# A change to a kernel

A Trainium2 kernel in raw Bass. Each change is traced through the code before it is run; then its result is given, and at the end why.

## The inputs

From the reference program:

~~~python
kernel_name = 'mk_vit_tower_postln_d1_tok_img1024_r4_734a75'
~~~

The reference program's inputs, by name, type and shape:

~~~text
x: float32 [32, 3, 96, 96]
L0_tok_W: float32 [256, 768]
L0_tok_b: float32 [256]
L0_tok_cls_token: float32 [1, 1, 256]
L0_tok_pos_embedding: float32 [1, 37, 256]
L0_attn_Wp: float32 [256, 40]
L0_attn_bp: float32 [40]
L0_attn_Wv: float32 [256, 256]
L0_attn_Wo: float32 [256, 256]
L0_ffn_ln_gamma: float32 [256]
L0_ffn_ln_beta: float32 [256]
L0_ffn_fc1_q: int32 [256, 1024]
L0_ffn_fc1_scales: float32 [2, 1024]
L0_ffn_fc1_bias: float32 [1024]
L0_ffn_fc2_q: int32 [1024, 256]
L0_ffn_fc2_scales: float32 [8, 256]
L0_ffn_fc2_bias: float32 [256]
~~~

## The kernel

This version passes the check below.

~~~python
from contextlib import ExitStack
import concourse.bass as bass
from concourse import mybir
ALU = mybir.AluOpType
ACT = mybir.ActivationFunctionType
F32 = mybir.dt.float32
BF16 = mybir.dt.bfloat16
I32 = mybir.dt.int32
EPS = 1e-5
MASKED = -16384.0
ZERO_POINT = 128.0
def vit_block(nc, x, tok_W, tok_b, cls_token, pos, Wp, bp, Wv, Wo, ln_gamma, ln_beta,
              fc1_q, fc1_scales, fc1_bias, fc2_q, fc2_scales, fc2_bias, out):
    B, C, IMG, _ = x.shape
    D, PATCH_DIM = tok_W.shape
    T = pos.shape[1]
    NP = T - 1
    PATCH = 16
    GRID = IMG // PATCH
    KT = PATCH_DIM // 128
    E2 = D // 128
    HALF = B // 2
    HR = HALF * GRID
    HD = Wp.shape[1]
    H = 8
    DEPTH = HD // H
    DH = D // H
    HQ = 128 // 32
    HG = H // HQ
    NTOK = B * T
    IT = 3
    R = IT * T
    TILES = -(-B // IT)
    CI = 8
    CHUNKS = B // CI
    CP = CI * NP
    F = fc1_q.shape[1]
    FB = F // 128
    FQ = FB // 2
    G1, G2 = fc1_scales.shape[0], fc2_scales.shape[0]
    PARTS = 3
    FIRST = NTOK % 128
    OUTS = 1 + NTOK // 128
    PAIR = 2 * 128
    OUT_AT = {1: 0, 2: 1, 3: 2, 4: 3, 5: 4, 7: 5, 8: 6, 9: 7, 10: 8}
    TURN_AT = {2: 0, 3: 1, 4: 2, 5: 3, 6: 4, 8: 5, 9: 6, 10: 7, 11: 8}
    HIDDEN_AT = {3: 0, 5: 1, 8: 2, 10: 3}
    SECOND_HALF_AT = {5: 1, 8: 3, 10: 5}
    BOTH_HALVES_AT = {4: 0, 6: 2, 9: 4, 11: 6}
    FIRST_HALF_AT = {4: 1, 7: 3, 9: 5}
    LAST = 11
    NA, NB = 4, 8
    SIGNS = NA + NB
    FIRST_SIGN = 2
    def images(t):
        return min(IT, B - t * IT)
    def rows(t):
        return images(t) * T
    def there(t):
        return 0 <= t < TILES
    def width(b):
        return 128 if b else FIRST
    def first_token(b):
        return FIRST + 128 * (b - 1) if b else 0
    def tokens_of(b):
        return slice(first_token(b), first_token(b) + width(b))
    def in_pair(b):
        at = width(b - 1) if b % 2 else 0
        return slice(at, at + width(b))
    def pair_width(p):
        return width(2 * p) + width(2 * p + 1)
    with ExitStack() as ctx:
        def sb(name, shape, dt=F32):
            return ctx.enter_context(nc.sbuf_tensor(name, shape, dt))
        def ps(name, shape):
            return ctx.enter_context(nc.psum_tensor(name, shape, F32))
        def sem(name):
            return ctx.enter_context(nc.semaphore(name))
        bank_s = ps("bank_s", [128, 4, 512])
        bank_p = ps("bank_p", [128, 512])
        bank_w = ps("bank_w", [128, 512])
        bank_o = ps("bank_o", [128, 512])
        bank_z = ps("bank_z", [128, 512])
        ident = sb("ident", [128, 128])
        allowed = sb("allowed", [128, IT, T])
        ones_keys = sb("ones_keys", [128, DH])
        weight_row = sb("weight_row", [1, HQ, NA, NB])
        weight_col = sb("weight_col", [128, 1])
        var_scale = sb("var_scale", [128, 3])
        var_shift = sb("var_shift", [128, 3])
        exponents = sb("exponents", [128, 3])
        quarter_eps = sb("quarter_eps", [128, 1])
        half_power = sb("half_power", [128, 1])
        x_rows = sb("x_rows", [HR, 2 * C, PATCH * IMG])
        x_pat = sb("x_pat", [HR, 2, GRID, PATCH * PATCH])
        xT = sb("xT", [128, KT, 2, GRID, HR])
        w_rows = sb("w_rows", [128, E2, PATCH_DIM])
        wT = sb("wT", [128, KT, D])
        pos_rows = sb("pos_rows", [T, D])
        N_VEC = 4 * E2
        vec_rows = sb("vec_rows", [N_VEC, 128])
        vec_cols = sb("vec_cols", [128, N_VEC])
        tokb_col, cls_col, gamma_col, beta_col = (vec_cols[:, i * E2:(i + 1) * E2] for i in range(4))
        posb = sb("posb", [128, E2, T])
        hT = sb("hT", [128, E2, NTOK])
        wvp = sb("wvp", [128, E2, D + HD])
        signs = sb("signs", [128, H, SIGNS])
        phi = sb("phi", [128, H, NA * NB])
        phi_q = sb("phi_q", [128, HG, R])
        phi_k = sb("phi_k", [128, HG, R])
        probs = sb("probs", [128, HQ, HG, R])
        values = [sb(f"values{i}", [128, D]) for i in range(2)]
        recip = sb("recip", [128, HG, R])
        ctxT = sb("ctxT", [128, E2, NTOK])
        wo = sb("wo", [128, E2, D])
        stats = sb("stats", [128, 6])
        mv = sb("mv", [128, 2])
        var3 = sb("var3", [128, 3])
        rstd3 = sb("rstd3", [128, 3])
        undo = sb("undo", [128, 1])
        n2 = [sb(f"n2_{i}", [128, D]) for i in range(2)]
        carry = [sb(f"carry{i}", [128, D]) for i in range(4)]
        hnT = [sb(f"hnT{i}", [128, E2, PAIR]) for i in range(2)]
        q1 = sb("q1", [128, G1, F], I32)
        q2 = sb("q2", [128, G2, D], I32)
        s1 = sb("s1", [128, G1, F])
        s2 = sb("s2", [128, G2, D])
        w1 = sb("w1", [128, G1, F])
        w2 = sb("w2", [128, G2, D])
        BIAS = 32 * PARTS
        BIAS_COLS = 2 * 128 + HD
        bias_f = sb("bias_f", [BIAS, BIAS_COLS])
        bias_rest = sb("bias_rest", [BIAS, BIAS_COLS])
        bias_mid = sb("bias_mid", [BIAS, BIAS_COLS], BF16)
        bias_parts = sb("bias_parts", [BIAS, BIAS_COLS], BF16)
        path_bias = bias_parts[:, 2 * 128:BIAS_COLS]
        own_block = sb("own_block", [BIAS, FQ, PAIR], BF16)
        each_token = sb("each_token", [BIAS, R], BF16)
        b2 = sb("b2", [128, D])
        b2_quarter = sb("b2_quarter", [128, D])
        th = [sb(f"th{i}", [128, 2, PAIR]) for i in range(2)]
        act2 = sb("act2", [128, FB, PAIR])
        res = sb("res", [128, D])
        fstats = sb("fstats", [128, 6])
        fmv = sb("fmv", [128, 2])
        fvar = sb("fvar", [128, 1])
        frstd = sb("frstd", [128, 1])
        fin = [sb(f"fin{i}", [128, D]) for i in range(2)]
        w_in = [sem(f"w_in{i}") for i in range(C)]
        x_in = [sem(f"x_in{i}") for i in range(2 * C)]
        vec_in, pos_in, bias_in, b2_in = sem("vec_in"), sem("pos_in"), sem("bias_in"), sem("b2_in")
        wvp_in, wo_in = sem("wvp_in"), sem("wo_in")
        q1_in, q2_in, s1_in, s2_in = sem("q1_in"), sem("q2_in"), sem("s1_in"), sem("s2_in")
        ident_set, weight_set, consts, bias_step = sem("ident_set"), sem("weight_set"), sem("consts"), sem("bias_step")
        b2_ready = sem("b2_ready")
        wT_psum, wT_ready = sem("wT_psum"), sem("wT_ready")
        vec_psum, vec_ready, posb_step, cls_ready = sem("vec_psum"), sem("vec_ready"), sem("posb_step"), sem("cls_ready")
        x_pat_ready = sem("x_pat_ready")
        xT_psum, xT_dve, xT_act = sem("xT_psum"), sem("xT_dve"), sem("xT_act")
        tok_psum, hT_ready = sem("tok_psum"), sem("hT_ready")
        dequant = sem("dequant")
        proj_psum, signs_ready, values_ready = sem("proj_psum"), sem("signs_ready"), sem("values_ready")
        pairs_step, phi_ready, phi_psum = sem("pairs_step"), sem("phi_ready"), sem("phi_psum")
        phi_copied = sem("phi_copied")
        score_psum, exp_ready, probs_ready, ctx_psum = sem("score_psum"), sem("exp_ready"), sem("probs_ready"), sem("ctx_psum")
        recip_ready, ctxT_ready = sem("recip_ready"), sem("ctxT_ready")
        attn_psum, stats_ready, mv_ready, var3_ready = sem("attn_psum"), sem("stats_ready"), sem("mv_ready"), sem("var3_ready")
        rstd3_ready, n2_ready = sem("rstd3_ready"), sem("n2_ready")
        carry_step, n2T_psum, hnT_ready = sem("carry_step"), sem("n2T_psum"), sem("hnT_ready")
        y_psum, th_ready, act_ready, z_psum = sem("y_psum"), sem("th_ready"), sem("act_ready"), sem("z_psum")
        res_ready, fstats_ready, fmv_ready = sem("res_ready"), sem("fstats_ready"), sem("fmv_ready")
        fvar_ready, frstd_ready, fin_ready = sem("fvar_ready"), sem("frstd_ready"), sem("fin_ready")
        stored = [sem(f"stored{i}") for i in range(2)]
        N_VEC_IN, N_WVP_IN = 4, 2
        N_CONST = 13
        out_flat = out.rearrange("b t d -> (b t) d")
        w_by_channel = tok_W.rearrange("(e p) (c k) -> c p e k", p=128, c=C)
        def chunk_of(t):
            return (min(B, (t + 1) * IT) - 1) // CI
        def columns(t):
            return slice(t * R, t * R + rows(t))
        def image_rows(ap, n):
            return ap.rearrange("p (b t) -> p b t", t=n)
        def by_group(ap, n):
            return ap.rearrange("p (g n) -> p g n", g=HG)[:, :, 0:n]
        def hidden_block(p, j):
            return bank_s[:, j, :].rearrange("p (i n) -> p i n", i=2)[:, :, 0:pair_width(p)]
        def first_half_bank(chunk, e):
            return ((bank_p, bank_o), (bank_z, bank_w))[chunk][e]
        block = ctx.enter_context(nc.Block())
        @block.sync
        def _(sp):
            def x_block(n):
                half, c = divmod(n, C)
                src = x[half * HALF:(half + 1) * HALF, c].rearrange("b (g i) w -> b g (i w)", i=PATCH)
                sp.dma_start(x_rows[:, n, :], src).then_inc(x_in[n], 16)
            for c in range(C):
                sp.dma_start(w_rows[:, :, c * 256:(c + 1) * 256], w_by_channel[c]).then_inc(w_in[c], 16)
                x_block(c)
            sp.dma_start(wvp[:, :, 0:D], Wv.rearrange("(e p) n -> p e n", p=128)).then_inc(wvp_in, 16)
            sp.dma_start(wvp[:, :, D:D + HD], Wp.rearrange("(e p) n -> p e n", p=128)).then_inc(wvp_in, 16)
            for c in range(C):
                x_block(C + c)
            sp.dma_start(wo[:], Wo.rearrange("(e p) n -> p e n", p=128)).then_inc(wo_in, 16)
            sp.dma_start(q1[:], fc1_q.rearrange("(g p) n -> p g n", p=128)).then_inc(q1_in, 16)
            sp.dma_start(s1[:].rearrange("p g n -> p (g n)"),
                         fc1_scales.rearrange("(o g) n -> o (g n)", o=1).broadcast_to([128, G1 * F])).then_inc(s1_in, 16)
            sp.dma_start(q2[:], fc2_q.rearrange("(g p) n -> p g n", p=128)).then_inc(q2_in, 16)
            sp.dma_start(s2[:].rearrange("p g n -> p (g n)"),
                         fc2_scales.rearrange("(o g) n -> o (g n)", o=1).broadcast_to([128, G2 * D])).then_inc(s2_in, 16)
            for b in range(OUTS):
                sp.wait_ge(fin_ready, b + 1)
                sp.dma_start(out_flat[tokens_of(b), :], fin[b % 2][0:width(b), :]).then_inc(stored[b % 2], 16)
            sp.wait_ge(stored[0], 16 * ((OUTS + 1) // 2))
            sp.wait_ge(stored[1], 16 * (OUTS // 2))
        @block.gpsimd
        def _(pool):
            pool.memset(ident[:], 1.0).then_inc(ident_set, 1)
            def bias_step_done(ins):
                ins.then_inc(bias_step, 1)
            bias_step_done(pool.memset(bias_f[:], 0.0))
            pool.wait_ge(ident_set, 1)
            pool.affine_select(out=ident[:], in_=ident[:], compare_op=ALU.is_equal, fill=0.0, base=0,
                               pattern=[[-1, 128]], channel_multiplier=1).then_inc(ident_set, 1)
            by_b = weight_row[:].rearrange("o i a b -> o (i a) b")
            pool.memset(weight_row[:], 1 / 32).then_inc(weight_set, 1)
            pool.wait_ge(weight_set, 1)
            pool.memset(by_b[:, :, 1:7].rearrange("o r (b s) -> o r b s", s=3)[:, :, :, 0], 3 / 32).then_inc(weight_set, 1)
            pool.memset(by_b[:, :, 0], 7 / 32).then_inc(weight_set, 1)
            pool.memset(by_b[:, :, 3], 15 / 32).then_inc(weight_set, 1)
            pool.wait_ge(weight_set, 4)
            pool.memset(weight_row[:, :, 1:3, 3], 31 / 32).then_inc(weight_set, 1)
            def const(ins):
                ins.then_inc(consts, 1)
            const(pool.memset(signs[:], 1.0))
            const(pool.memset(each_token[:], 1.0))
            const(pool.memset(ones_keys[:], 1.0))
            const(pool.memset(allowed[:], 1.0))
            const(pool.memset(var_scale[:], 1 + EPS))
            const(pool.memset(var_shift[:], EPS * EPS))
            const(pool.memset(exponents[:], -0.5))
            const(pool.memset(quarter_eps[:], EPS / 4))
            const(pool.memset(half_power[:], -0.5))
            pool.wait_ge(consts, 9)
            const(pool.memset(var_scale[:, 0:1], 1.0))
            const(pool.memset(var_shift[:, 0:1], EPS))
            const(pool.memset(exponents[:, 2:3], 0.5))
            allowed_step = pool.affine_select(out=allowed[:], in_=allowed[:], compare_op=ALU.is_ge, fill=0.0, base=0,
                                              pattern=[[-T, IT], [0, T]], channel_multiplier=1)
            allowed_step.then_inc(bias_step, 1)
            pool.wait_ge(bias_in, 2 * PARTS * 16)
            pool.wait_ge(bias_step, 2)
            bias_step_done(pool.tensor_copy(bias_parts[:], bias_f[:]))
            pool.wait_ge(bias_step, 3)
            bias_step_done(pool.tensor_tensor(bias_rest[:], bias_f[:], bias_parts[:], ALU.subtract))
            pool.wait_ge(bias_step, 4)
            bias_step_done(pool.tensor_copy(bias_mid[:], bias_rest[:]))
            pool.wait_ge(bias_step, 5)
            bias_step_done(pool.tensor_copy(bias_parts[32:64], bias_mid[32:64]))
            pool.wait_ge(bias_step, 6)
            bias_step_done(pool.tensor_tensor(bias_parts[64:96], bias_rest[64:96], bias_mid[64:96], ALU.subtract))
            pool.wait_ge(bias_step, 7)
            const(pool.affine_select(out=allowed[:], in_=allowed[:], compare_op=ALU.is_ge, fill=0.0, base=0,
                                     pattern=[[T, IT], [1, T]], channel_multiplier=-1))
            pool.wait_ge(consts, N_CONST)
            bias_step_done(pool.memset(own_block[:], 0.0))
            pool.wait_ge(bias_step, 8)
            for part in range(PARTS):
                some = own_block[32 * part:32 * (part + 1)]
                bias_step_done(pool.affine_select(out=some, in_=some, compare_op=ALU.not_equal, fill=1.0, base=0,
                                                  pattern=[[1, FQ], [0, PAIR]], channel_multiplier=-1))
                pool.wait_ge(bias_step, 9 + part)
            def subset_products(t):
                n = rows(t)
                pool.wait_ge(signs_ready, t + 1)
                pool.tensor_tensor(signs[0:n, :, 0], signs[0:n, :, 2], signs[0:n, :, 3], ALU.mult).then_inc(pairs_step, 1)
                s3 = signs[0:n, :, 4:5].broadcast_to([n, H, 2])
                pool.tensor_tensor(signs[0:n, :, 8:10], signs[0:n, :, 5:7], s3, ALU.mult).then_inc(pairs_step, 1)
                pool.wait_ge(pairs_step, 3 * t + 2)
                s5 = signs[0:n, :, 6:7].broadcast_to([n, H, 2])
                s4_s34 = signs[0:n, :, 5:11].rearrange("p h (a s) -> p h a s", s=3)[:, :, :, 0]
                pool.tensor_tensor(signs[0:n, :, 10:12], s4_s34, s5, ALU.mult).then_inc(pairs_step, 1)
            def norm_powers(b):
                w = width(b)
                pool.wait_ge(var3_ready, b + 1)
                pool.tensor_tensor(rstd3[0:w, :], var3[0:w, :], exponents[0:w, :], ALU.pow).then_inc(rstd3_ready, 1)
            def carry_over(b):
                w = width(b)
                pool.wait_ge(rstd3_ready, b + 1)
                pool.tensor_tensor(undo[0:w, :], rstd3[0:w, 0:1], rstd3[0:w, 2:3], ALU.mult).then_inc(carry_step, 1)
                pool.wait_ge(n2_ready, b + 1)
                pool.wait_ge(carry_step, 3 * b + 1)
                if b > 3:
                    pool.wait_ge(res_ready, b - 3)
                pool.tensor_scalar(carry[b % 4][0:w, :], n2[b % 2][0:w, :], undo[0:w, 0:1], 1.0, ALU.mult,
                                   ALU.mult).then_inc(carry_step, 1)
                pool.wait_ge(carry_step, 3 * b + 2)
                pool.tensor_tensor(carry[b % 4][0:w, :], carry[b % 4][0:w, :], b2_quarter[0:w, :], ALU.add).then_inc(carry_step, 1)
            def final_power(b):
                w = width(b)
                pool.wait_ge(fmv_ready, b + 1)
                pool.tensor_tensor(fvar[0:w], fmv[0:w, 1:2], quarter_eps[0:w], ALU.add).then_inc(fvar_ready, 1)
                pool.wait_ge(fvar_ready, b + 1)
                pool.tensor_tensor(frstd[0:w], fvar[0:w], half_power[0:w], ALU.pow).then_inc(frstd_ready, 1)
            subset_products(0)
            for a in range(LAST + 1):
                if there(a + 1):
                    subset_products(a + 1)
                if a == 0:
                    pool.wait_ge(b2_in, 16)
                    pool.tensor_scalar(b2_quarter[:], b2[:], 0.25, 1.0, ALU.mult, ALU.mult).then_inc(b2_ready, 1)
                    pool.wait_ge(b2_ready, 1)
                if a in SECOND_HALF_AT:
                    final_power(SECOND_HALF_AT[a])
                if a in BOTH_HALVES_AT:
                    final_power(BOTH_HALVES_AT[a])
                if a in OUT_AT:
                    norm_powers(OUT_AT[a])
                    carry_over(OUT_AT[a])
            norm_powers(OUTS - 1)
            carry_over(OUTS - 1)
            for b in range(OUTS - 3, OUTS):
                final_power(b)
        @block.tensor
        def _(pe):
            mm = pe.matmul
            def turn_weight(c):
                pe.wait_ge(w_in[c], 16)
                if c > 0:
                    pe.wait_ge(xT_act, c)
                for i in range(2):
                    for e in range(E2):
                        last = pe.transpose(bank_s[:, 2 + i, e * 128:(e + 1) * 128],
                                            w_rows[:, e, (2 * c + i) * 128:(2 * c + i + 1) * 128], ident[:])
                last.then_inc(wT_psum, 1)
            def turn_vectors():
                pe.wait_ge(vec_in, 16 * N_VEC_IN)
                pe.wait_ge(pos_in, 16)
                pe.wait_ge(weight_set, 5)
                for e in range(E2):
                    pe.transpose(bank_w[:, e * T:(e + 1) * T], pos_rows[:, e * 128:(e + 1) * 128], ident[0:T, 0:T])
                at = E2 * T
                pe.transpose(bank_w[:, at:at + N_VEC], vec_rows[:], ident[0:N_VEC, 0:N_VEC])
                pe.transpose(bank_w[:, at + N_VEC:at + N_VEC + 1], weight_row[:].rearrange("o i a b -> o (i a b)"),
                             ident[0:1, 0:1]).then_inc(vec_psum, 1)
            def turn_block(n):
                pe.wait_ge(x_pat_ready, n + 1)
                for ih in range(2):
                    if n > 0:
                        pe.wait_ge(xT_act if ih else xT_dve, n)
                    if n < C and ih == 1:
                        pe.wait_ge(wT_ready, n + 1)
                    for g in range(GRID):
                        last = pe.transpose(bank_s[:, 2 * ih + g // 3, (g % 3) * HR:(g % 3 + 1) * HR],
                                            x_pat[:, n % 2, g, ih * 128:(ih + 1) * 128], ident[0:HR, 0:HR])
                    last.then_inc(xT_psum, 1)
            def patches(k, c):
                half, part = divmod(c, CHUNKS // 2)
                at = part * CI * GRID
                return xT[:, k, half, :, at:at + CI * GRID]
            def project_channel(n, c):
                pe.wait_ge(wT_ready, n + 1)
                for e in range(E2):
                    for k in (2 * n, 2 * n + 1):
                        if c == 0 and e == 0:
                            pe.wait_ge(xT_act if k % 2 else xT_dve, n + 1)
                        last = mm(first_half_bank(c, e)[:, 0:CP], wT[:, k, e * 128:(e + 1) * 128], patches(k, c),
                                  start=(k == 0), stop=(k == KT - 1))
                    if n == C - 1:
                        last.then_inc(tok_psum, 1)
            def project(c, e):
                for k in range(KT):
                    if e == 0 and c == 2 and k >= KT - 2:
                        pe.wait_ge(xT_act if k % 2 else xT_dve, 2 * C)
                    last = mm(bank_z[:, 0:CP], wT[:, k, e * 128:(e + 1) * 128], patches(k, c), start=(k == 0),
                              stop=(k == KT - 1))
                last.then_inc(tok_psum, 1)
            def values_and_signs(t):
                n = rows(t)
                pe.wait_ge(hT_ready, E2 * (chunk_of(t) + 1))
                pe.wait_ge(cls_ready, E2)
                if t == 0:
                    pe.wait_ge(wvp_in, 16 * N_WVP_IN)
                    pe.wait_ge(posb_step, E2)
                    pe.wait_ge(consts, 2)
                    pe.wait_ge(bias_step, 7)
                else:
                    pe.wait_ge(phi_copied, t)
                mm(bank_p[0:n, 0:D + HD], hT[:, 0, columns(t)], wvp[:, 0, :], start=True, stop=False)
                mm(bank_p[0:n, 0:D + HD], hT[:, 1, columns(t)], wvp[:, 1, :], start=False, stop=False)
                mm(bank_p[0:n, D:D + HD], each_token[:, 0:n], path_bias, start=False, stop=True).then_inc(proj_psum, 1)
            def turn_phi(t):
                n = rows(t)
                pe.wait_ge(phi_ready, t + 1)
                pe.wait_ge(values_ready, t + 1)
                flat = phi[:].rearrange("p h s -> p (h s)")
                for g in range(HG):
                    last = pe.transpose(bank_p[:, g * R:g * R + n], flat[0:n, g * 128:(g + 1) * 128], ident[0:n, 0:n])
                last.then_inc(phi_psum, 1)
            def score(t):
                n = rows(t)
                pe.wait_ge(phi_copied, t + 1)
                if t == 0:
                    pe.wait_ge(xT_act, 2 * C - 1)
                    pe.wait_ge(xT_dve, 2 * C - 1)
                else:
                    pe.wait_ge(exp_ready, t)
                if t == 1:
                    pe.wait_ge(xT_act, 2 * C)
                    pe.wait_ge(xT_dve, 2 * C)
                if t - 1 in HIDDEN_AT:
                    pe.wait_ge(act_ready, 4 * HIDDEN_AT[t - 1] + 4)
                for g in range(HG):
                    for i in range(HQ):
                        last = mm(bank_s[0:n, i, g * R:g * R + n], phi_k[32 * i:32 * (i + 1), g, 0:n],
                                  phi_q[32 * i:32 * (i + 1), g, 0:n], start=True, stop=True)
                last.then_inc(score_psum, 1)
            def weigh(t):
                n = rows(t)
                pe.wait_ge(probs_ready, t + 1)
                if t == 0:
                    pe.wait_ge(hT_ready, 2 * E2)
                else:
                    pe.wait_ge(ctxT_ready, t)
                for g in range(HG):
                    for i in range(HQ):
                        h = HQ * g + i
                        mm(bank_w[32 * i:32 * (i + 1), g * R:g * R + n], values[t % 2][0:n, h * DH:(h + 1) * DH],
                           probs[0:n, i, g, 0:n], start=True, stop=True)
                sums = by_group(bank_w[:, HG * R:2 * HG * R], n)
                for i in range(HQ):
                    last = mm(sums[32 * i:32 * (i + 1)], ones_keys[0:n, :], probs[0:n, i, :, 0:n], start=True, stop=True)
                last.then_inc(ctx_psum, 1)
            def attention_out(b):
                w = width(b)
                done = (first_token(b) + w - 1) // R + 1
                pe.wait_ge(ctxT_ready, done)
                if b == 0:
                    pe.wait_ge(wo_in, 16)
                else:
                    pe.wait_ge(hnT_ready, b)
                mm(bank_o[0:w, 0:D], ctxT[:, 0, tokens_of(b)], wo[:, 0, :], start=True, stop=False)
                mm(bank_o[0:w, 0:D], ctxT[:, 1, tokens_of(b)], wo[:, 1, :], start=False, stop=False)
                mm(bank_o[0:w, 0:128], hT[:, 0, tokens_of(b)], ident[:], start=False, stop=False)
                mm(bank_o[0:w, 128:D], hT[:, 1, tokens_of(b)], ident[:], start=False, stop=True).then_inc(attn_psum, 1)
            def turn_normed(b):
                w = width(b)
                pe.wait_ge(n2_ready, b + 1)
                for e in range(E2):
                    last = pe.transpose(bank_o[:, e * 128:e * 128 + w], n2[b % 2][0:w, e * 128:(e + 1) * 128], ident[0:w, 0:w])
                last.then_inc(n2T_psum, 1)
            def hidden(p, j):
                n = pair_width(p)
                if j == 0:
                    pe.wait_ge(hnT_ready, 2 * p + 2)
                    if p == 0:
                        pe.wait_ge(dequant, 1)
                        pe.wait_ge(bias_step, 11)
                        pe.wait_ge(exp_ready, 4)
                    elif p == 1:
                        pe.wait_ge(exp_ready, 6)
                    elif p == 2:
                        pe.wait_ge(exp_ready, 9)
                    else:
                        pe.wait_ge(exp_ready, TILES)
                if p == OUTS // 2 - 1:
                    pe.wait_ge(act_ready, 4 * (p - 1) + j + 1)
                block = hidden_block(p, j)
                mm(block, bias_parts[:, (j // 2) * 128:(j // 2 + 1) * 128],
                   own_block[:, 2 * (j % 2):2 * (j % 2) + 2, 0:n], start=True, stop=False)
                for i in range(2):
                    f = 2 * j + i
                    for e in range(E2):
                        last = mm(block[:, i], w1[:, e, f * 128:(f + 1) * 128], hnT[p % 2][:, e, 0:n], start=False,
                                  stop=(i == 1 and e == E2 - 1))
                last.then_inc(y_psum, 1)
            def feed_forward_out(b, q):
                w = width(b)
                pe.wait_ge(act_ready, 4 * (b // 2) + 2 * q + 2)
                if q == 0 and b > 0:
                    pe.wait_ge(res_ready, b)
                if b == 0:
                    pe.wait_ge(dequant, 2 + q)
                    pe.wait_ge(hT_ready, E2 * CHUNKS)
                for f in range(q * FQ, (q + 1) * FQ):
                    last = mm(bank_z[0:w, 0:D], act2[:, f, in_pair(b)], w2[:, f, :], start=(f == 0), stop=(f == FB - 1))
                last.then_inc(z_psum, 1)
            pe.wait_ge(ident_set, 2)
            turn_weight(0)
            turn_vectors()
            turn_block(0)
            project_channel(0, 0)
            turn_weight(1)
            turn_block(1)
            pe.wait_ge(posb_step, E2)
            pe.wait_ge(vec_ready, 1)
            project_channel(0, 1)
            turn_weight(2)
            project_channel(1, 0)
            turn_block(2)
            project_channel(1, 1)
            project_channel(2, 0)
            turn_block(C)
            values_and_signs(0)
            project_channel(2, 1)
            turn_block(C + 1)
            for a in range(LAST):
                turn_phi(a)
                if there(a - 1):
                    weigh(a - 1)
                score(a)
                if there(a + 1):
                    values_and_signs(a + 1)
                if a in TURN_AT:
                    turn_normed(TURN_AT[a])
                if a == 0:
                    pe.wait_ge(exp_ready, 1)
                    turn_block(C + 2)
                    pe.wait_ge(hT_ready, E2 + 1)
                    project(2, 0)
                if a == 1:
                    pe.wait_ge(hT_ready, 2 * E2 + 1)
                    project(2, 1)
                if a == 2:
                    pe.wait_ge(hT_ready, 3 * E2)
                    project(3, 0)
                if a == 3:
                    pe.wait_ge(hT_ready, 3 * E2 + 1)
                    project(3, 1)
                if a in SECOND_HALF_AT:
                    feed_forward_out(SECOND_HALF_AT[a], 1)
                if a in HIDDEN_AT:
                    for j in range(4):
                        hidden(HIDDEN_AT[a], j)
                if a in BOTH_HALVES_AT:
                    feed_forward_out(BOTH_HALVES_AT[a], 0)
                    feed_forward_out(BOTH_HALVES_AT[a], 1)
                if a in FIRST_HALF_AT:
                    feed_forward_out(FIRST_HALF_AT[a], 0)
                if a in OUT_AT:
                    attention_out(OUT_AT[a])
            weigh(TILES - 1)
            turn_normed(OUTS - 2)
            feed_forward_out(OUTS - 4, 0)
            feed_forward_out(OUTS - 4, 1)
            attention_out(OUTS - 1)
            feed_forward_out(OUTS - 3, 0)
            feed_forward_out(OUTS - 3, 1)
            turn_normed(OUTS - 1)
            for j in range(4):
                hidden(OUTS // 2 - 1, j)
            for b in (OUTS - 2, OUTS - 1):
                feed_forward_out(b, 0)
                feed_forward_out(b, 1)
        @block.scalar
        def _(act):
            act.dma_start(pos_rows[:], pos.rearrange("o t d -> (o t) d")).then_inc(pos_in, 16)
            for i, vec in enumerate((tok_b.rearrange("(e p) -> e p", p=128),
                                     cls_token.rearrange("o q (e p) -> (o q e) p", p=128),
                                     ln_gamma.rearrange("(e p) -> e p", p=128),
                                     ln_beta.rearrange("(e p) -> e p", p=128))):
                act.dma_start(vec_rows[i * E2:(i + 1) * E2], vec).then_inc(vec_in, 16)
            act.wait_ge(bias_step, 1)
            for part in range(PARTS):
                act.dma_start(bias_f[32 * part:32 * part + 1, 2 * 128:BIAS_COLS],
                              bp.rearrange("(o n) -> o n", o=1)).then_inc(bias_in, 16)
                act.dma_start(bias_f[32 * part:32 * part + FQ, 0:2 * 128].rearrange("i (q p) -> i q p", q=2),
                              fc1_bias.rearrange("(q i p) -> i q p", i=FQ, p=128)).then_inc(bias_in, 16)
            act.preload_act_table(ACT.Exp)
            act.dma_start(b2[:], fc2_bias.rearrange("(o n) -> o n", o=1).broadcast_to([128, D])).then_inc(b2_in, 16)
            def weight_columns(c):
                act.wait_ge(wT_psum, c + 1)
                act.activation(wT[:, 2 * c:2 * c + 2, :], bank_s[:, 2:4, 0:D], ACT.Copy).then_inc(wT_ready, 1)
            def x_columns(n):
                act.wait_ge(xT_psum, 2 * n + 2)
                half, c = divmod(n, C)
                act.activation(xT[:, 2 * c + 1, half].rearrange("p (a g) r -> p a (g r)", a=2),
                               bank_s[:, 2:4, 0:3 * HR], ACT.Copy).then_inc(xT_act, 1)
            def signs_of(t):
                n = rows(t)
                act.wait_ge(proj_psum, t + 1)
                if t > 0:
                    act.wait_ge(phi_ready, t)
                else:
                    act.wait_ge(consts, 1)
                act.activation(signs[0:n, :, FIRST_SIGN:FIRST_SIGN + DEPTH],
                               bank_p[0:n, D:D + HD].rearrange("p (h d) -> p h d", d=DEPTH), ACT.Tanh,
                               scale=0.5).then_inc(signs_ready, 1)
            def values_of(t):
                n = rows(t)
                if t > 1:
                    act.wait_ge(ctx_psum, t - 1)
                act.activation(values[t % 2][0:n, :], bank_p[0:n, 0:D], ACT.Copy).then_inc(values_ready, 1)
            def phi_columns(t):
                n = rows(t)
                act.wait_ge(phi_psum, t + 1)
                if t > 0:
                    act.wait_ge(score_psum, t)
                act.activation(phi_q[:, :, 0:n], by_group(bank_p[:, 0:HG * R], n), ACT.Copy)
                act.activation(phi_k[:, :, 0:n], by_group(bank_p[:, 0:HG * R], n), ACT.Copy,
                               scale=weight_col[:, 0:1]).then_inc(phi_copied, 1)
            def exponentials(t):
                n = rows(t)
                act.wait_ge(score_psum, t + 1)
                if t > 0:
                    act.wait_ge(ctx_psum, t)
                scores = bank_s[0:n, :, 0:HG * R].rearrange("p i (g q) -> p i g q", g=HG)
                act.activation(probs[0:n, :, :, 0:n], scores[:, :, :, 0:n], ACT.Exp, scale=1.0 / DEPTH).then_inc(exp_ready, 1)
            def tanh_of(p, j):
                act.wait_ge(y_psum, 4 * p + j + 1)
                if 4 * p + j > 1:
                    act.wait_ge(act_ready, 4 * p + j - 1)
                act.activation(th[j % 2][:, :, 0:pair_width(p)], hidden_block(p, j), ACT.Tanh, scale=0.5).then_inc(th_ready, 1)
            def normed_columns(b):
                w = width(b)
                act.wait_ge(n2T_psum, b + 1)
                if b > 3:
                    act.wait_ge(y_psum, 4 * (b // 2 - 1))
                for e in range(E2):
                    last = act.activation(hnT[b // 2 % 2][:, e, in_pair(b)], bank_o[:, e * 128:e * 128 + w], ACT.Identity,
                                          scale=gamma_col[:, e:e + 1], bias=beta_col[:, e:e + 1])
                last.then_inc(hnT_ready, 1)
            for n in range(C):
                weight_columns(n)
                x_columns(n)
            act.wait_ge(vec_ready, 1)
            x_columns(C)
            signs_of(0)
            values_of(0)
            x_columns(C + 1)
            for a in range(LAST):
                phi_columns(a)
                exponentials(a)
                if there(a + 1):
                    signs_of(a + 1)
                    values_of(a + 1)
                if a == 0:
                    x_columns(C + 2)
                if a in TURN_AT:
                    normed_columns(TURN_AT[a])
                if a in HIDDEN_AT:
                    for j in range(4):
                        tanh_of(HIDDEN_AT[a], j)
            for b in (OUTS - 2, OUTS - 1):
                normed_columns(b)
            for j in range(4):
                tanh_of(OUTS // 2 - 1, j)
        @block.vector
        def _(dve):
            tt, ts, stt = dve.tensor_tensor, dve.tensor_scalar, dve.scalar_tensor_tensor
            def by_patch(n):
                dve.wait_ge(x_in[n], 16)
                if n >= 2:
                    dve.wait_ge(xT_psum, 2 * n - 2)
                dve.tensor_copy(x_pat[:, n % 2].rearrange("p g (i j) -> p g i j", i=PATCH),
                                x_rows[:, n, :].rearrange("p (i g j) -> p g i j", i=PATCH, g=GRID)).then_inc(x_pat_ready, 1)
            def x_columns(n):
                dve.wait_ge(xT_psum, 2 * n + 1)
                half, c = divmod(n, C)
                dve.tensor_copy(xT[:, 2 * c, half].rearrange("p (a g) r -> p a (g r)", a=2),
                                bank_s[:, 0:2, 0:3 * HR]).then_inc(xT_dve, 1)
            def position_columns():
                dve.wait_ge(vec_psum, 1)
                at = E2 * T
                dve.tensor_copy(vec_cols[:], bank_w[:, at:at + N_VEC]).then_inc(posb_step, 1)
                dve.tensor_copy(weight_col[:], bank_w[:, at + N_VEC:at + N_VEC + 1]).then_inc(vec_ready, 1)
                dve.wait_ge(posb_step, 1)
                for e in range(E2):
                    ts(posb[:, e, 1:T], bank_w[:, e * T + 1:(e + 1) * T], tokb_col[:, e:e + 1], None, ALU.add)
                    tt(posb[:, e, 0:1], bank_w[:, e * T:e * T + 1], cls_col[:, e:e + 1], ALU.add).then_inc(posb_step, 1)
            def class_tokens():
                dve.wait_ge(posb_step, 1 + E2)
                for e in range(E2):
                    dve.tensor_copy(image_rows(hT[:, e, :], T)[:, :, 0], posb[:, e, 0:1].broadcast_to([128, B])).then_inc(cls_ready, 1)
            def tokens(c, e):
                dve.wait_ge(tok_psum, E2 * c + e + 1)
                bank = first_half_bank(c, e) if c < 2 else bank_z
                of_chunk = image_rows(hT[:, e, c * CI * T:(c + 1) * CI * T], T)[:, :, 1:T]
                found = bank[:, 0:CP].rearrange("p (j b i) -> p b i j", j=GRID, i=GRID)
                where = posb[:, e, 1:T].rearrange("p (o i j) -> p o i j", o=1, j=GRID)
                tt(of_chunk.rearrange("p b (i j) -> p b i j", j=GRID), found,
                   where.broadcast_to([128, CI, GRID, GRID]), ALU.add).then_inc(hT_ready, 1)
            def products(t):
                n = rows(t)
                dve.wait_ge(pairs_step, 3 * t + 3)
                if t > 0:
                    dve.wait_ge(phi_psum, t)
                tt(phi[0:n].rearrange("p h (a b) -> p h a b", a=NA),
                   signs[0:n, :, 0:NA].rearrange("p h (a o) -> p h a o", o=1).broadcast_to([n, H, NA, NB]),
                   signs[0:n, :, NA:SIGNS].rearrange("p h (o b) -> p h o b", o=1).broadcast_to([n, H, NA, NB]),
                   ALU.mult).then_inc(phi_ready, 1)
            def keep_allowed(t):
                n = rows(t)
                if t == 0:
                    dve.wait_ge(consts, N_CONST)
                dve.wait_ge(exp_ready, t + 1)
                by_head = probs[0:n].rearrange("p i g q -> p (i g) q")[:, :, 0:n]
                keep = allowed[0:n].rearrange("p (o b) q -> p o (b q)", o=1)[:, :, 0:n]
                tt(by_head, by_head, keep.broadcast_to([n, H, n]), ALU.mult).then_inc(probs_ready, 1)
            def normalise_ctx(t):
                n = rows(t)
                dve.wait_ge(ctx_psum, t + 1)
                dve.reciprocal(recip[:, :, 0:n], by_group(bank_w[:, HG * R:2 * HG * R], n)).then_inc(recip_ready, 1)
                dve.wait_ge(recip_ready, t + 1)
                tt(ctxT[:, :, columns(t)], by_group(bank_w[:, 0:HG * R], n), recip[:, :, 0:n], ALU.mult).then_inc(ctxT_ready, 1)
            def normalise(b):
                w = width(b)
                dve.wait_ge(attn_psum, b + 1)
                dve.bn_stats(stats[0:w, :], bank_o[0:w, 0:D]).then_inc(stats_ready, 1)
                dve.wait_ge(stats_ready, b + 1)
                dve.bn_aggr(mv[0:w, :], stats[0:w, :]).then_inc(mv_ready, 1)
                dve.wait_ge(mv_ready, b + 1)
                if b > 0:
                    dve.wait_ge(rstd3_ready, b)
                stt(out=var3[0:w, :], in0=var_scale[0:w, :], scalar=mv[0:w, 1:2], in1=var_shift[0:w, :], op0=ALU.mult,
                    op1=ALU.add).then_inc(var3_ready, 1)
            def normed(b):
                w = width(b)
                dve.wait_ge(rstd3_ready, b + 1)
                if b > 1:
                    dve.wait_ge(n2T_psum, b - 1)
                    dve.wait_ge(carry_step, 3 * (b - 2) + 2)
                ts(n2[b % 2][0:w, :], bank_o[0:w, 0:D], mv[0:w, 0:1], rstd3[0:w, 1:2], ALU.subtract, ALU.mult).then_inc(n2_ready, 1)
            def silu(p, j):
                dve.wait_ge(th_ready, 4 * p + j + 1)
                if p > 0:
                    dve.wait_ge(z_psum, 4 * p)
                n = pair_width(p)
                stt(out=act2[:, 2 * j:2 * j + 2, 0:n], in0=th[j % 2][:, :, 0:n], scalar=1.0, in1=hidden_block(p, j),
                    op0=ALU.add, op1=ALU.mult).then_inc(act_ready, 1)
            def residual(b):
                w = width(b)
                dve.wait_ge(z_psum, 2 * b + 2)
                dve.wait_ge(carry_step, 3 * b + 3)
                if b > 0:
                    dve.wait_ge(fin_ready, b)
                stt(out=res[0:w, :], in0=bank_z[0:w, 0:D], scalar=0.125, in1=carry[b % 4][0:w, :], op0=ALU.mult,
                    op1=ALU.add).then_inc(res_ready, 1)
            def measure_residual(b):
                w = width(b)
                dve.wait_ge(res_ready, b + 1)
                dve.bn_stats(fstats[0:w, :], res[0:w, :]).then_inc(fstats_ready, 1)
                dve.wait_ge(fstats_ready, b + 1)
                dve.bn_aggr(fmv[0:w, :], fstats[0:w, :]).then_inc(fmv_ready, 1)
            def final(b):
                w = width(b)
                dve.wait_ge(frstd_ready, b + 1)
                if b > 1:
                    dve.wait_ge(stored[b % 2], 16 * (b // 2))
                ts(fin[b % 2][0:w, :], res[0:w, :], fmv[0:w, 0:1], frstd[0:w, 0:1], ALU.subtract, ALU.mult).then_inc(fin_ready, 1)
            def first_weights():
                dve.wait_ge(q1_in, 16)
                dve.wait_ge(s1_in, 16)
                stt(out=w1[:], in0=q1[:], scalar=-ZERO_POINT, in1=s1[:], op0=ALU.add, op1=ALU.mult).then_inc(dequant, 1)
            def second_weights(q):
                dve.wait_ge(q2_in, 16)
                dve.wait_ge(s2_in, 16)
                groups = slice(q * G2 // 2, (q + 1) * G2 // 2)
                stt(out=w2[:, groups, :], in0=q2[:, groups, :], scalar=-ZERO_POINT, in1=s2[:, groups, :], op0=ALU.add,
                    op1=ALU.mult).then_inc(dequant, 1)
            by_patch(0)
            x_columns(0)
            position_columns()
            by_patch(1)
            class_tokens()
            x_columns(1)
            by_patch(2)
            x_columns(2)
            by_patch(C)
            tokens(0, 0)
            tokens(0, 1)
            x_columns(C)
            by_patch(C + 1)
            products(0)
            tokens(1, 0)
            tokens(1, 1)
            x_columns(C + 1)
            by_patch(C + 2)
            for a in range(LAST):
                if there(a - 1):
                    normalise_ctx(a - 1)
                keep_allowed(a)
                if there(a + 1):
                    products(a + 1)
                if a == 0:
                    x_columns(C + 2)
                    tokens(2, 0)
                if a == 1:
                    tokens(2, 1)
                    first_weights()
                if a == 2:
                    tokens(3, 0)
                    second_weights(0)
                if a == 3:
                    tokens(3, 1)
                    second_weights(1)
                if a in SECOND_HALF_AT:
                    residual(SECOND_HALF_AT[a])
                    measure_residual(SECOND_HALF_AT[a])
                if a in HIDDEN_AT:
                    silu(HIDDEN_AT[a], 0)
                if a in SECOND_HALF_AT:
                    final(SECOND_HALF_AT[a])
                if a in HIDDEN_AT:
                    for j in range(1, 4):
                        silu(HIDDEN_AT[a], j)
                if a in BOTH_HALVES_AT:
                    residual(BOTH_HALVES_AT[a])
                    measure_residual(BOTH_HALVES_AT[a])
                if a in OUT_AT:
                    normalise(OUT_AT[a])
                if a in BOTH_HALVES_AT:
                    final(BOTH_HALVES_AT[a])
                if a in OUT_AT:
                    normed(OUT_AT[a])
            normalise_ctx(TILES - 1)
            residual(OUTS - 4)
            measure_residual(OUTS - 4)
            normalise(OUTS - 1)
            final(OUTS - 4)
            normed(OUTS - 1)
            residual(OUTS - 3)
            measure_residual(OUTS - 3)
            final(OUTS - 3)
            for j in range(4):
                silu(OUTS // 2 - 1, j)
            for b in (OUTS - 2, OUTS - 1):
                residual(b)
                measure_residual(b)
                final(b)
_INS = ["x", "L0_tok_W", "L0_tok_b", "L0_tok_cls_token", "L0_tok_pos_embedding", "L0_attn_Wp", "L0_attn_bp",
        "L0_attn_Wv", "L0_attn_Wo", "L0_ffn_ln_gamma", "L0_ffn_ln_beta", "L0_ffn_fc1_q", "L0_ffn_fc1_scales",
        "L0_ffn_fc1_bias", "L0_ffn_fc2_q", "L0_ffn_fc2_scales", "L0_ffn_fc2_bias"]
def kernel(**inputs):
    import numpy as np
    import concourse.bacc as bacc
    from concourse.bass_utils import run_bass_kernel_spmd
    nc = bacc.Bacc("TRN2", target_bir_lowering=False, num_devices=1)
    arrays, args = {}, []
    for name in _INS:
        a = np.ascontiguousarray(inputs[name])
        arrays[f"in_{name}"] = a
        args.append(nc.dram_tensor(f"in_{name}", a.shape, mybir.dt.from_np(a.dtype), kind="ExternalInput").ap())
    B = inputs["x"].shape[0]
    _, T, D = inputs["L0_tok_pos_embedding"].shape
    args.append(nc.dram_tensor("out_0", (B, T, D), F32, kind="ExternalOutput").ap())
    vit_block(nc, *args)
    r = run_bass_kernel_spmd(nc, [arrays], core_ids=[0])
    return r.results[0]["out_0"]
~~~

## The check

Each version is built for the chip and then run in the instruction-level simulator with its race detector on. The run must end, and the outputs must be finite and agree with the reference within bounds. A version can fail by a data race, a semaphore race, a deadlock, NaN or inf, wrong values, a read of memory that it has not written, or a refusal by the build. The simulator fills memory that was never written with NaN and refuses most reads of bytes that still belong to an earlier tile.

## Change 1, to the kernel above

~~~diff
--- before.py
+++ after.py
@@ -119,6 +119,8 @@
         rstd3 = sb("rstd3", [128, 3])
         undo = sb("undo", [128, 1])
         n2 = [sb(f"n2_{i}", [128, D]) for i in range(2)]
+        h_rows = sb("h_rows", [128, D])
+        x1 = [sb(f"x1_{i}", [128, D]) for i in range(2)]
         carry = [sb(f"carry{i}", [128, D]) for i in range(4)]
         hnT = [sb(f"hnT{i}", [128, E2, PAIR]) for i in range(2)]
         q1 = sb("q1", [128, G1, F], I32)
@@ -164,6 +166,7 @@
         phi_copied = sem("phi_copied")
         score_psum, exp_ready, probs_ready, ctx_psum = sem("score_psum"), sem("exp_ready"), sem("probs_ready"), sem("ctx_psum")
         recip_ready, ctxT_ready = sem("recip_ready"), sem("ctxT_ready")
+        hrow_psum, hrow_ready, x1_ready = sem("hrow_psum"), sem("hrow_ready"), sem("x1_ready")
         attn_psum, stats_ready, mv_ready, var3_ready = sem("attn_psum"), sem("stats_ready"), sem("mv_ready"), sem("var3_ready")
         rstd3_ready, n2_ready = sem("rstd3_ready"), sem("n2_ready")
         carry_step, n2T_psum, hnT_ready = sem("carry_step"), sem("n2T_psum"), sem("hnT_ready")
@@ -435,14 +438,20 @@
                 w = width(b)
                 done = (first_token(b) + w - 1) // R + 1
                 pe.wait_ge(ctxT_ready, done)
+                pe.wait_ge(hrow_ready, b + 1)
                 if b == 0:
                     pe.wait_ge(wo_in, 16)
                 else:
                     pe.wait_ge(hnT_ready, b)
                 mm(bank_o[0:w, 0:D], ctxT[:, 0, tokens_of(b)], wo[:, 0, :], start=True, stop=False)
-                mm(bank_o[0:w, 0:D], ctxT[:, 1, tokens_of(b)], wo[:, 1, :], start=False, stop=False)
-                mm(bank_o[0:w, 0:128], hT[:, 0, tokens_of(b)], ident[:], start=False, stop=False)
-                mm(bank_o[0:w, 128:D], hT[:, 1, tokens_of(b)], ident[:], start=False, stop=True).then_inc(attn_psum, 1)
+                mm(bank_o[0:w, 0:D], ctxT[:, 1, tokens_of(b)], wo[:, 1, :], start=False, stop=True).then_inc(attn_psum, 1)
+            def turn_residual(b):
+                w = width(b)
+                if b > 0:
+                    pe.wait_ge(n2_ready, b)
+                for e in range(E2):
+                    last = pe.transpose(bank_o[0:w, D + e * 128:D + (e + 1) * 128], hT[:, e, tokens_of(b)], ident[:])
+                last.then_inc(hrow_psum, 1)
             def turn_normed(b):
                 w = width(b)
                 pe.wait_ge(n2_ready, b + 1)
@@ -512,6 +521,7 @@
                 if there(a + 1):
                     values_and_signs(a + 1)
                 if a in TURN_AT:
+                    turn_residual(TURN_AT[a] + 1)
                     turn_normed(TURN_AT[a])
                 if a == 0:
                     pe.wait_ge(exp_ready, 1)
@@ -519,6 +529,7 @@
                     pe.wait_ge(hT_ready, E2 + 1)
                     project(2, 0)
                 if a == 1:
+                    turn_residual(0)
                     pe.wait_ge(hT_ready, 2 * E2 + 1)
                     project(2, 1)
                 if a == 2:
@@ -540,6 +551,7 @@
                 if a in OUT_AT:
                     attention_out(OUT_AT[a])
             weigh(TILES - 1)
+            turn_residual(OUTS - 1)
             turn_normed(OUTS - 2)
             feed_forward_out(OUTS - 4, 0)
             feed_forward_out(OUTS - 4, 1)
@@ -606,6 +618,12 @@
                     act.wait_ge(ctx_psum, t)
                 scores = bank_s[0:n, :, 0:HG * R].rearrange("p i (g q) -> p i g q", g=HG)
                 act.activation(probs[0:n, :, :, 0:n], scores[:, :, :, 0:n], ACT.Exp, scale=1.0 / DEPTH).then_inc(exp_ready, 1)
+            def residual_rows(b):
+                w = width(b)
+                act.wait_ge(hrow_psum, b + 1)
+                if b > 0:
+                    act.wait_ge(x1_ready, b)
+                act.activation(h_rows[0:w, :], bank_o[0:w, D:2 * D], ACT.Copy).then_inc(hrow_ready, 1)
             def tanh_of(p, j):
                 act.wait_ge(y_psum, 4 * p + j + 1)
                 if 4 * p + j > 1:
@@ -636,13 +654,17 @@
                     values_of(a + 1)
                 if a == 0:
                     x_columns(C + 2)
+                if a == 1:
+                    residual_rows(0)
                 if a in TURN_AT:
                     normed_columns(TURN_AT[a])
+                    residual_rows(TURN_AT[a] + 1)
                 if a in HIDDEN_AT:
                     for j in range(4):
                         tanh_of(HIDDEN_AT[a], j)
-            for b in (OUTS - 2, OUTS - 1):
-                normed_columns(b)
+            normed_columns(OUTS - 2)
+            residual_rows(OUTS - 1)
+            normed_columns(OUTS - 1)
             for j in range(4):
                 tanh_of(OUTS // 2 - 1, j)
         @block.vector
@@ -706,7 +728,10 @@
             def normalise(b):
                 w = width(b)
                 dve.wait_ge(attn_psum, b + 1)
-                dve.bn_stats(stats[0:w, :], bank_o[0:w, 0:D]).then_inc(stats_ready, 1)
+                dve.wait_ge(hrow_ready, b + 1)
+                tt(x1[b % 2][0:w, :], h_rows[0:w, :], bank_o[0:w, 0:D], ALU.add).then_inc(x1_ready, 1)
+                dve.wait_ge(x1_ready, b + 1)
+                dve.bn_stats(stats[0:w, :], x1[b % 2][0:w, :]).then_inc(stats_ready, 1)
                 dve.wait_ge(stats_ready, b + 1)
                 dve.bn_aggr(mv[0:w, :], stats[0:w, :]).then_inc(mv_ready, 1)
                 dve.wait_ge(mv_ready, b + 1)
@@ -720,7 +745,7 @@
                 if b > 1:
                     dve.wait_ge(n2T_psum, b - 1)
                     dve.wait_ge(carry_step, 3 * (b - 2) + 2)
-                ts(n2[b % 2][0:w, :], bank_o[0:w, 0:D], mv[0:w, 0:1], rstd3[0:w, 1:2], ALU.subtract, ALU.mult).then_inc(n2_ready, 1)
+                ts(n2[b % 2][0:w, :], x1[b % 2][0:w, :], mv[0:w, 0:1], rstd3[0:w, 1:2], ALU.subtract, ALU.mult).then_inc(n2_ready, 1)
             def silu(p, j):
                 dve.wait_ge(th_ready, 4 * p + j + 1)
                 if p > 0:
~~~

### Trace

1. The hunks in order.
   - SBUF gains `h_rows` [128, D] and `x1` (two of [128, D]).
   - Semaphores gain `hrow_psum`, `hrow_ready` and `x1_ready`.
   - `attention_out` gains `pe.wait_ge(hrow_ready, b + 1)`, loses its two identity matmuls, and stops on the second `wo` matmul.
   - `turn_residual` transposes `hT` into `bank_o` columns D to 2D.
   - PE calls it at each `TURN_AT` trip with b+1, at a = 1 with 0, and after the loop with OUTS-1.
   - ACT gains `residual_rows`, called at matching places; the tail loop is unrolled.
   - DVE `normalise` adds `h_rows` and `bank_o` into `x1`, and takes its statistics there.
   - `normed` reads `x1` rather than `bank_o`.

2. Sizes. Two banks of three `HR` groups give GRID = 6, so IMG = 96, NP = 36, T = 37 and R = 111. Four chunks of eight give B = 32, HR = 96, NTOK = 1184, FIRST = 32, OUTS = 10, TILES = 11. H = 8 with DH = 32 gives D = 256. DEPTH = 5 gives HD = 40. The feed-forward blocks give F = 1024, G1 = 2, G2 = 8.

3. Does SBUF still hold everything? Bytes per partition:
   - constants up to `half_power`: 1644
   - `x_rows` 36864, `x_pat` 12288, `xT` 27648: total 78444
   - `w_rows`, `wT`, `pos_rows`, `vec_rows`, `vec_cols`, `posb`: 14152, total 92596
   - `hT` 9472, `wvp` 2368, `signs` 384, `phi` 1024, `phi_q` and `phi_k` 1776, `probs` 3552: total 111172
   - `values` 2048, `recip` 888, `ctxT` 9472, `wo` 2048, small norm tiles 60: total 125688
   - `n2` 2048, `carry` 4096, `hnT` 4096: total 135928
   - six weight tensors of 8192: total 185080
   - bias tensors 3552, `own_block` 2048, `each_token` 222, `b2` pair 2048: total 192950
   - `th` 4096, `act2` 8192, `res` 1024, small tiles 40, `fin` 2048: total 208350

   The new tensors add 3072, for 211422. The Trainium skill's SBUF page gives about 208 KiB usable, which leaves about 1,400 bytes. Rounding each tensor up to 32 bytes costs about 420 and to 64 bytes about 1120, so both still fit. The margin is thin, yet the sum stays below the limit.

4. Are the new operands legal? The transpose takes `hT[:, e, tokens_of(b)]`, [128, w], with `ident[:]` [128, 128], into [w, 128]. Columns 256 to 511 fp32 end exactly at the 2 KiB bank. `residual_rows` reads PSUM and writes SBUF. The new `tt` has one PSUM input and one SBUF input, and all start at partition 0, so the one-PSUM-input rule for VectorE holds.

5. Which blocks get a turn? PE makes b = 0 at a = 1, b = 1 to 5 at a = 2 to 6, b = 6, 7, 8 at a = 8, 9, 10, and b = 9 after the loop. `TURN_AT[11]` lies outside `range(LAST)`, so nothing is doubled. ACT makes the same ten in the same order, and the counts match b + 1.

6. Is `hT` written before each turn? For b = 0 and 1, tokens 0 to 159 lie in chunk 0; `values_and_signs(0)` already waited for `hT_ready` 2 and `cls_ready`. For b = 5, tokens 544 to 671, at a = 6 `values_and_signs(7)` has waited for chunk 2, that is tokens through 887. For b = 9, tokens 1056 to 1183, `values_and_signs(10)` waited for chunk 3. All bytes are present.

7. Could `turn_residual(0)`, which has no wait for the bank, hit an old `bank_o` user? `first_half_bank(0, 1)` is `bank_o`, read by `tokens(0, 1)`. That is the second `hT_ready` increment, and `values_and_signs(0)` waited for 2 earlier on PE. It is ordered.

8. Later turns, for instance b = 4 at a = 5: `pe.wait_ge(n2_ready, 4)` means `normed(3)` finished. `normed(3)` follows the chain `x1_ready`, `stats_ready`, `mv_ready`, `var3_ready`, `rstd3_ready`, so the DVE `tt` reading `bank_o` is over. ACT's earlier reads are over too, because `attention_out(3)` waited for `hrow_ready` 4 and `hnT_ready` 3.

9. Does ACT read `bank_o` while PE writes `turn_normed`? PE issues `turn_residual(b+1)` and then `turn_normed(b)`. ACT runs `normed_columns(b)` first, waiting for `n2T_psum` b+1; MATMULs complete in program order, so both transposes have landed. The next PE write, `attention_out(b+1)`, waits for `hnT_ready` b+1 and `hrow_ready` b+2. At a = 1, `residual_rows(0)` follows `hrow_psum` 1, and `attention_out(0)` waits for `hrow_ready` 1. No collision is open.

10. Does DVE collide with ACT? `normalise(b)` waits for `attn_psum` and `hrow_ready` b+1, so ACT's copy has ended; the next ACT read waits on `n2T_psum`, past `normed(b)`.

11. Do accumulate flags harm data? A first matmul clears bits, not bytes. `attention_out` now has two matmuls, with no other `bank_o` group between them on PE. The transposed residual survives `turn_normed` and is copied out before the next attention group.

12. `h_rows` is a single buffer: `residual_rows(b)` waits for `x1_ready` b, so `tt(b-1)` has read it. For `x1[b % 2]`, the write at b follows `normed(b-2)`, since `attn_psum` b+1 lies behind `turn_normed(b-2)` and its `n2_ready` wait. `bn_stats(b-2)` was closed by `stats_ready`. The self-wait on `x1_ready` covers the same-engine read.

13. Is there a cycle? `turn_residual(b)` asks only what `turn_normed(b-1)` next asks. At a = 1, PE reaches `hrow_psum` 1 before `project(2, 1)`, ACT copies after `values_of(2)`, then `attention_out(0)` needs `ctxT_ready` 1, from `normalise_ctx(0)` at the head of DVE trip 1. In a later trip, `residual_rows(b)` needs `x1_ready` b from the previous trip. In the tail, ACT runs `normed_columns(8)` with `y_psum` 12 already reached, then `residual_rows(9)` with `x1_ready` 9 from a = 10, and PE `attention_out(9)` follows. Every wait is fed.

14. Values: `x1` is attention plus the token row, the sum formerly made by identity matmuls. `norm_powers`, `carry_over` and the `n2` waits are unchanged, and no wait was removed.

15. Weighing: no fault was found. The riskiest new access is PE's transpose into `bank_o` while DVE or ACT might still read it; `pe.wait_ge(n2_ready, b)` with `pe.wait_ge(hrow_ready, b + 1)` closes it. The remaining doubt is the SBUF margin of about 1.4 KiB before rounding. The forecast is a pass.

Verdict before the run: it passes the check (chance of passing: 86 in 100).

### Result

The version passed the check. It also gave the right result on a Trainium2 chip.

## Why change 1 passed

A near version failed with a data race:

~~~text
PsumBankConflict: PSUM bank conflict (core 0): Activation READ(bank_o) and the earlier PE WRITE(bank_o) both use PSUM bank 6, partitions 0-31, and nothing orders them: the earlier instruction is PE instruction #198 and engine Activation is only synchronized with PE instructions through #196.
Prior Instruction I-623 :  PE Matmult out=[dt.float32@bank_o_set+384:[[512, 128], [1, 128]]] in=[dt.float32@ident_set:[[128, 128], [1, 128]], dt.float32@hT_set+1216:[[2368, 128], [1, 128]]] start_tensor_calc=True stop_tensor_calc=True is_transpose=True tile_size=(128, 128) tile_position=(0, 0)  update:S[hrow_psum]++1
[cut]
~~~

From that version to this one:

~~~diff
--- before.py
+++ after.py
@@ -448,4 +448,6 @@
             def turn_residual(b):
                 w = width(b)
+                if b > 0:
+                    pe.wait_ge(n2_ready, b)
                 for e in range(E2):
                     last = pe.transpose(bank_o[0:w, D + e * 128:D + (e + 1) * 128], hT[:, e, tokens_of(b)], ident[:])
@@ -520,6 +522,6 @@
                     values_and_signs(a + 1)
                 if a in TURN_AT:
+                    turn_residual(TURN_AT[a] + 1)
                     turn_normed(TURN_AT[a])
-                    turn_residual(TURN_AT[a] + 1)
                 if a == 0:
                     pe.wait_ge(exp_ready, 1)
@@ -550,6 +552,6 @@
                     attention_out(OUT_AT[a])
             weigh(TILES - 1)
+            turn_residual(OUTS - 1)
             turn_normed(OUTS - 2)
-            turn_residual(OUTS - 1)
             feed_forward_out(OUTS - 4, 0)
             feed_forward_out(OUTS - 4, 1)
~~~

After `tokens(0, 1)`, `bank_o` is one PSUM bank with two tenants: columns 0 to 255 hold attention or the normed transpose, columns 256 to 511 the turned residual. The Trainium skill's PSUM page decides the case: two engines on one bank and quadrant collide even at disjoint columns.

The tightest place is `normed_columns(b)`, which reads `bank_o` on ACT once `n2T_psum` reaches b+1. In this version `turn_residual(TURN_AT[a] + 1)` is issued before `turn_normed(TURN_AT[a])`. Per the TensorE page, matmuls complete in program order, so that increment also proves the residual transposes landed. The next PE write, `attention_out(b+1)`, waits for `hnT_ready` and `hrow_ready`.

The near version issued the residual turn last. Its message shows a transpose from `hT_set+1216` (1184 + 32: e = 1, token 32, so b = 1) into `bank_o_set+384`, updating `hrow_psum`. That is #198, while ACT was synchronised only through #196, likely the last transpose of `turn_normed(0)`. The ACT read is likely `normed_columns(0)`.

Moving the turn earlier would expose DVE's read of `bank_o` in `normalise(b-1)`. The added `pe.wait_ge(n2_ready, b)` orders that, since `normed(b-1)` follows the read through `x1_ready` and the statistics chain. The move without this wait was not run.

The trace in hindsight. The forecast was right. Step 9 decided it: the issue order plus `n2T_psum` covers ACT's read; step 8 covers DVE's.

Step 15 is false in its closing: "`pe.wait_ge(n2_ready, b)` with `pe.wait_ge(hrow_ready, b + 1)` closes it". Against `normed_columns(b-1)`, the guard for `turn_residual(b)` is its place before `turn_normed(b-1)`, as step 9 says. And `hrow_ready` b+1 is raised after that transpose, so it guards `attention_out(b)` instead.

The SBUF sum recounts to 208350 + 3072 = 211422, leaving about 1,400 of about 212,800; the build accepting it settles that doubt.

To carry over. When a second PE result is put in other columns of a PSUM bank, check that each reader's engine is ordered, directly or through another engine's wait, after the last PE write to that bank and quadrant (a semaphore raised by that write or by a later matmul shows it), and that the earlier write waits for the previous reader.
